# A change to a kernel

A Trainium2 kernel in raw Bass. Each change is traced through the code before it is run; then its result is given, and at the end why.

## The inputs

From the reference program:

~~~python
kernel_name = 'mk_recurrent_d1_jaxref_r8_f52d35'
~~~

The reference program's inputs, by name, type and shape:

~~~text
L0_attn_hidden_states: float32 [2, 1024, 512]
L0_attn_in_proj_w: float32 [512, 2048]
L0_attn_conv_w: float32 [1024, 4]
L0_attn_conv_b: float32 [1024]
L0_attn_x_proj_w: float32 [64, 1024]
L0_attn_dt_proj_w: float32 [1024, 32]
L0_attn_dt_bias: float32 [1024]
L0_attn_A_log: float32 [1024, 16]
L0_attn_D_param: float32 [1024]
L0_attn_out_proj_w: float32 [512, 1024]
L0_attn_dt_ln_w: float32 [32]
L0_attn_B_ln_w: float32 [16]
L0_attn_C_ln_w: float32 [16]
L0_ffn_gate_q: int32 [1376, 512]
L0_ffn_gate_scale: float32 [1376]
L0_ffn_gate_A: float32 [512, 32]
L0_ffn_gate_B: float32 [32, 1376]
L0_ffn_up_q: int32 [1376, 512]
L0_ffn_up_scale: float32 [1376]
L0_ffn_up_A: float32 [512, 32]
L0_ffn_up_B: float32 [32, 1376]
L0_ffn_down_q: int32 [512, 1376]
L0_ffn_down_scale: float32 [512]
L0_ffn_down_A: float32 [1376, 32]
L0_ffn_down_B: float32 [32, 512]
~~~

## The kernel

This version passes the check below. Parts that the changes do not touch are left out, as marked.

~~~python
from contextlib import ExitStack
import numpy as np
import concourse.bass as bass
from concourse import mybir
F32 = mybir.dt.float32
I32 = mybir.dt.int32
ALU = mybir.AluOpType
ACT = mybir.ActivationFunctionType
AX = mybir.AxisListType
P = 128
NB, L, H = 2, 1024, 512
D, NS, R, KC = 1024, 16, 32, 4
E = R + 2 * NS
I = 1376
IT = 12
IM = 116
HK, DB, TB = H // P, D // P, L // P
HALVES, DH = 2, DB // 2
CH = L // HALVES
JD = CH // P
LN_EPS, RMS_EPS = 1e-5, 1e-6
# ... lines 22 to 45 stand in the diff
        def sb(name, shape, dt=F32):
            return ctx.enter_context(nc.sbuf_tensor(name, shape, dt))
        def sem(name):
# ... lines 49 to 54 stand in the diff
        dt = sb("dt", [P, DH, L])
        dtx = sb("dtx", [P, DH, L])
        yT = sb("yT", [P, TB, DH * P])
        hb = sb("hb", [P, 2 * DH, L])
        ub = sb("ub", [P, 2, L])
        bn = sb("bn", [P, 2, L])
        hid = sb("hid", [P, IT, CH])
        w_dn = sb("w_dn", [P, IT, H])
        w_ts = sb("w_ts", [P, 2, 2 * HK * IM])
        th = sb("th", [P, 2, CH])
        ident = sb("ident", [P, P])
        cc = sb("cc", [P, DB, NCC])
# ... lines 67 to 73 left out
        tmp = hb
        wx = hb[:, DH, 0:DB * E].rearrange("p (k e) -> p k e", e=E)
        ssT = hb[0:E, DH + 1, :]
        wdt = hb[0:R, DH + 2, 0:D]
        sq = hb[:, DH + 3, 0:TB * E].rearrange("p (a e) -> p a e", e=E)
        xt = dt[:, :, :].rearrange("p i (s c) -> p (i s) c", c=H)
        gt = dtx[:, :, :].rearrange("p i (s c) -> p (i s) c", c=H)
        hid_flat = hid[:, :, :].rearrange("p a c -> p (a c)")
# ... lines 82 to 91 left out
        w_is = w_ts[:, :, 0:HK * P].rearrange("p t (k j) -> p t k j", k=HK)
        hc = cc[:, :, CW:CB + 1]
        negA = cc[:, :, AL:AL + NS]
        psA = ctx.enter_context(nc.psum_tensor("psA", [P, 2, L], F32))
        psT = ctx.enter_context(nc.psum_tensor("psT", [P, 2, 512], F32))
        psM = ctx.enter_context(nc.psum_tensor("psM", [P, 2, 512], F32))
# ... lines 98 to 108 left out
        s_wst = [sem("s_wst0"), sem("s_wst1")]
# ... lines 110 to 119 left out
        s_tfd = sem("s_Td_full")
        s_af = sem("s_A_free")
        s_mf = sem("s_M_free")
        s_w = [sem("s_w0"), sem("s_w1")]
        s_wp = sem("s_wp")
# ... lines 125 to 140 left out
        s_dtr = sem("s_dtr")
        s_abs = sem("s_abs")
        s_e = sem("s_e")
        s_e1 = sem("s_e1")
        s_ln = sem("s_ln")
        s_nd = sem("s_nd")
        s_rl = sem("s_rl")
        s_dt = sem("s_dt")
        s_dtx = sem("s_dtx")
        s_yz = sem("s_yz")
        s_B = [sem("s_B0"), sem("s_B1")]
        s_u = sem("s_u")
        s_a = sem("s_a")
        s_scan = sem("s_scan")
# ... lines 155 to 165 stand in the diff
        s_sp = sem("s_sp")
        s_o = sem("s_o")
        s_out = sem("s_out")
        CREDITS = {
            "vector": [(s_tdve, 2), (s_af, 2), (s_mf, 2), (s_deq, 2), (s_lrr, 3), (s_xc, 2), (s_scan, 2), (s_y, 1), (s_ybr, 1)],
# ... lines 171 to 177 stand in the diff
        def t_group(b, h, n, tb):
            return b * T_DVE + h * (NS * TB) + n * TB + tb
        def a_use(b, j):
            return b * A_USES + j
        def w_use(b, off):
# ... lines 183 to 198 stand in the diff
            return psM[:, 1, :] if use % 3 == 0 else psT[:, use % 3 - 1, :]
        def b_loads(b, h, pair):
            return b * (16 * HALVES * NS // 2) + (16 * (h * NS // 2 + 1)) + pair * 16
        def give_credits(engine, name):
            for s, n in CREDITS[name]:
                engine.sem_inc(s, n)
        def after_wait(engine):
            engine.sem_inc(s_past, 1)
        block = ctx.enter_context(nc.Block())
        @block.sync
        def _(sp):
# ... lines 210 to 212 left out
            def load_small():
                sp.dma_start(wx, w_x).then_inc(s_wx, 16)
                sp.dma_start(wdt, w_dt).then_inc(s_wdt, 16)
            def load_w_in(b, m):
                sp.wait_ge(s_wp, w_use(b, m) + 1)
                sp.dma_start(w_is[:, m % 2, :, :], w_in[m]).then_inc(s_w[m % 2], 16)
            def load_q(it):
# ... lines 220 to 223 left out
                else:
                    sp.dma_start(qs[0:IM, t, 0:H], dn_q[it - IT]).then_inc(s_q[t], 16)
# ... lines 226 to 229 left out
            sp.dma_start(scales[:, 0:2 * IT * IM], gu_s.to_broadcast([P, 2 * IT * IM])).then_inc(s_fc, 16)
            sp.dma_start(scales[:, 2 * IT * IM:], dn_s.to_broadcast([P, H])).then_inc(s_fc, 16)
# ... lines 232 to 239 left out
            for b in range(NB):
                for m in range(DB):
                    if m + 2 < DB:
                        load_w_in(b, m + 2)
                    if b == 0:
                        for it in range(PT * m + 2, min(PT * m + PT + 2, 2 * IT)):
                            load_q(it)
                sp.wait_ge(s_tact, t_use(b, TB + 2) + 2)
                sp.dma_start(ss_rows[b], ssT).then_inc(s_bst, 16)
                sp.wait_ge(s_bst, 16 * b + 16)
                after_wait(sp)
                for h in range(HALVES):
# ... lines 252 to 308 stand in the diff
                    load_small()
                    sp.wait_ge(s_yb, blk(b, HALVES, 0))
                    load_x(b + 1)
                    load_w_in(b + 1, 0)
                    load_w_in(b + 1, 1)
                with sp.Fori(0, TB) as tb:
                    sp.wait_ge(s_o, b * TB + tb + 1)
                    sp.dma_start(out[b, bass.ts(tb, P), :], xt[:, tb, :]).then_inc(s_out, 16)
            sp.wait_ge(s_out, NB * TB * 16 + 16)
        @block.gpsimd
        def _(pool):
# ... lines 320 to 324 left out
            def layer_norm(b):
                pool.wait_ge(s_nm, b + 1)
                after_wait(pool)
                for tb in range(TB):
                    pool.tensor_scalar(yT[:, tb, :], yT[:, tb, :], rs[:, tb:tb + 1], nm[:, tb:tb + 1],
                                       ALU.mult, ALU.add).then_inc(s_xn, 1)
            layer_norm(0)
            for b in range(NB):
                for h in range(HALVES):
                    for i in range(DH):
                        k = blk(b, h, i)
                        pool.wait_ge(s_dt, k + 1)
                        pool.tensor_tensor(dtx[:, i, :], dt[:, i, :], xc[:, h * DH + i, :],
                                           ALU.mult).then_inc(s_dtx, 1)
                        if (h == 0 and i == 0) or (h > 0 and i == DH - 1):
                            pool.wait_ge(s_tfa, t_use(b, TB))
                            if h:
                                pool.wait_ge(s_yb, blk(b, h, 0))
                            after_wait(pool)
                            pool.memset(yT[:, :, :], 0.0).then_inc(s_yz, 1)
                    pool.wait_ge(s_dtx, blk(b, h, DH))
# ... lines 346 to 365 left out
        def _(act):
            give_credits(act, "scalar")
            def layer_norm(b):
                act.wait_ge(s_mv, b * TB + TB)
                act.activation(rs[:, :], mv[:, :, 1], ACT.Sqrt, bias=LN_EPS).then_inc(s_std, 1)
                for tb in range(TB):
                    act.wait_ge(s_tfa, t_use(b, tb) + 1)
                    act.activation(xnT[:, :, tb * P:(tb + 1) * P],
                                   psT[:, tb % 2, :].rearrange("p (k t) -> p k t", k=HK),
                                   ACT.Copy).then_inc(s_tact, 1)
            act.wait_ge(s_const, 32)
            act.activation(negA, negA, ACT.Exp).then_inc(s_negA, 1)
            layer_norm(0)
            for b in range(NB):
                def start_conv(m):
                    act.wait_ge(s_wp, w_use(b, m) + 3)
                    act.wait_ge(s_xc, b * DB + m + 1)
                    act.activation(tmp[:, m % 2, :], psA[:, m % 2, :], ACT.Identity,
                                   bias=hc[:, m, KC:KC + 1], scale=hc[:, m, KC - 1:KC]).then_inc(s_acc, 1)
                act.wait_ge(s_prep, 2)
                act.wait_ge(s_y, b * DB + 1)
                start_conv(0)
                for m in range(DB):
                    if m + 1 < DB:
                        start_conv(m + 1)
                    act.wait_ge(s_af, a_use(b, m) + 3)
                    act.activation(tmp[:, 2 + m % 2, :], tmp[:, m % 2, :], ACT.Tanh).then_inc(s_thc, 1)
                    if b == 0:
                        for it in range(PT * m, min(PT * (m + 1), IT)):
                            act.wait_ge(s_lrr, 2 * it + 5)
                            act.dma_start(w_gu[it], wf[:, it % 2, :]).then_inc(s_wst[it % 2], 16)
                v = psM[:, 0, :].rearrange("p (a e) -> p a e", e=E)
                act.wait_ge(s_xp, b + 1)
                act.activation(sq, v, ACT.Square).then_inc(s_sq, 1)
                act.activation(ssm[:, :, :], v, ACT.Copy).then_inc(s_xpr, 1)
                act.wait_ge(s_ms, 2 * b + 2)
                act.activation(ms[:, :, 0:1], ms[:, :, 0:1], ACT.Sqrt, bias=RMS_EPS, scale=1.0 / R).then_inc(s_rms, 1)
                act.activation(ms[:, :, 1:3], ms[:, :, 1:3], ACT.Sqrt, bias=RMS_EPS, scale=1.0 / NS).then_inc(s_rms, 1)
# ... lines 404 to 481 stand in the diff
            def layer_norm(b, tb):
                pe.wait_ge(s_xn, b * TB + tb + 1)
                pe.wait_ge(s_tact, t_use(b, tb) + 1)
                for k in range(HK):
                    mm = pe.transpose(psT[:, tb % 2, k * P:(k + 1) * P], yT[:, tb, k * P:(k + 1) * P], ident[:, :])
                mm.then_inc(s_tfa, 1)
            def in_proj(t, dst):
                for c in range(2):
                    for k in range(HK):
                        mm = pe.matmul(psA[:, dst, c * 512:(c + 1) * 512], w_is[:, t, k, :],
                                       xnT[:, k, c * 512:(c + 1) * 512], start=(k == 0), stop=(k == HK - 1))
                return mm
            def low_rank(it):
                if it < IT:
                    for gu in range(2):
                        use = 2 * it + gu
                        pe.wait_ge(s_lrr, use + 1)
                        at = (it * 2 + gu) * IM
                        for k in range(HK):
                            mm = pe.matmul(lr_bank(use)[:, k * IM:(k + 1) * IM],
                                           at_gu[:, gu * H + k * P:gu * H + (k + 1) * P], b_gu[:, at:at + IM],
                                           start=True, stop=True)
                        mm.then_inc(s_lr, 1)
                else:
# ... lines 506 to 508 left out
                    pe.matmul(lr_bank(use)[0:IM, :], at_dn[:, at:at + IM], b_dn, start=True, stop=True).then_inc(s_lr, 1)
# ... lines 510 to 512 left out
            for b in range(NB):
                pe.wait_ge(s_tact, t_use(b, TB) + 2)
                def x_part(m):
                    pe.wait_ge(s_w[m % 2], landed(b, m))
                    pe.wait_ge(s_af, a_use(b, m) + 1)
                    in_proj(m % 2, m % 2).then_inc(s_wp, 1)
                def x_proj(k):
                    pe.wait_ge(s_xc, b * DB + k + 3)
                    for tb in range(TB):
                        mm = pe.matmul(psM[:, 0, tb * E:(tb + 1) * E], xc[:, k, tb * P:(tb + 1) * P], wx[:, k, :],
# ... lines 523 to 528 left out
                pe.wait_ge(s_mf, b * M_USES + 2)
                for m in range(DB):
                    if m + 1 < DB:
# ... lines 532 to 537 left out
                x_proj(DB - 1).then_inc(s_xp, 1)
# ... lines 539 to 541 left out
                for t in range(2):
                    pe.wait_ge(s_tact, t_use(b, TB + t) + 1)
                    after_wait(pe)
                    for a in range(TB // 2):
                        mm = pe.transpose(psT[0:E, t, a * P:(a + 1) * P], ssm[:, t * TB // 2 + a, :], ident[:, :])
                    mm.then_inc(s_tfa, 1)
                pe.wait_ge(s_tact, t_use(b, TB + 2) + 2)
                for h in range(HALVES + 1):
                    def dt_proj(i):
                        if i == 0:
                            pe.wait_ge(s_wdt, b * 48 + 16 + 32 * h)
# ... lines 553 to 578 stand in the diff
                            if h:
                                pe.wait_ge(s_ybr, blk(b, h, 0) + 1)
                        pe.wait_ge(s_tdve, t_group(b, h, n, tb) + 1)
                        for i in range(DH):
                            mm = pe.transpose(psT[:, tb % 2, i * P:(i + 1) * P],
                                              hb[:, t * DH + i, tb * P:(tb + 1) * P], ident[:, :])
                        mm.then_inc(s_tfd, 1)
                    def gate_up(n, t, q, land):
                        gu = q // 2
                        if q == 0:
                            pe.wait_ge(s_w[t], land)
                        if q % 2 == 0:
                            pe.wait_ge(s_mf, m_half(b, h, 2 * n + gu) + 1)
                        for k in range(2 * (q % 2), 2 * (q % 2) + 2):
                            at = (gu * HK + k) * IM
                            mm = pe.matmul(psM[0:IM, gu, :], w_ts[:, t, at:at + IM],
# ... lines 595 to 635 stand in the diff
                    if b + 1 < NB and tb >= TB // 2:
                        layer_norm(b + 1, 2 * tb - TB)
# ... lines 638 to 643 stand in the diff
        @block.vector
        def _(dve):
            give_credits(dve, "vector")
            def stt(out, in0, scalar, in1, op0, op1):
                return dve.scalar_tensor_tensor(out=out, in0=in0, scalar=scalar, in1=in1, op0=op0, op1=op1)
            psT_row = psT[:, :, :].rearrange("p a c -> p (a c)")
# ... lines 650 to 656 left out
            def scale_shift(b):
# ... lines 658 to 660 left out
                stt(nm[:, :], mv[:, :, 0], -1.0, rs[:, :], ALU.mult, ALU.mult).then_inc(s_nm, 1)
            def ffn_weights(it):
                t = it % 2
                dve.wait_ge(s_q[t], 16 * (it // 2) + 16)
                if it < IT:
                    dve.wait_ge(s_wst[t], 16 * (it // 2) + 16)
                    for gu in range(2):
                        sl = slice(gu * HK * IM, (gu + 1) * HK * IM)
                        at = (2 * it + gu) * IM
                        scale = scales[:, at:at + IM].rearrange("p (k i) -> p k i", k=1).to_broadcast([P, HK, IM])
# ... lines 671 to 674 left out
                    for gu in range(2):
# ... lines 676 to 678 left out
                        stt(w, lr_bank(use)[:, 0:HK * IM], LR_SCALE, w, ALU.mult, ALU.add).then_inc(s_lrr, 1)
# ... lines 680 to 696 left out
            for b in range(NB):
                def conv(m, t):
                    dve.wait_ge(s_acc, b * DB + m + 1)
                    for k in range(KC - 2, -1, -1):
                        lag = KC - 1 - k
                        if k < KC - 2:
                            dve.wait_ge(s_tap, b * (2 * DB) + 2 * m + lag - 1)
                        ins = stt(tmp[:, t, lag:L], psA[:, t, 0:L - lag], hc[:, m, k:k + 1], tmp[:, t, lag:L],
                                  ALU.mult, ALU.add)
                        ins.then_inc(s_tap if k else s_af, 1)
                def conv_silu(m, t):
                    dve.wait_ge(s_thc, b * DB + m + 1)
                    stt(xc[:, m, :], tmp[:, 2 + t, :], 1.0, tmp[:, t, :], ALU.add, ALU.mult).then_inc(s_xc, 1)
                for m in range(DB):
# ... lines 711 to 718 left out
                dve.tensor_reduce(ms[:, :, 0:1], sq[:, :, 0:R], AX.X, ALU.add).then_inc(s_ms, 1)
                dve.tensor_reduce(ms[:, :, 1:3], sq[:, :, R:E].rearrange("p a (g n) -> p a g n", g=2), AX.X,
                                  ALU.add).then_inc(s_ms, 1)
# ... lines 722 to 725 left out
                for g, (lo, hi) in enumerate([(0, R), (R, R + NS), (R + NS, E)]):
                    dve.tensor_tensor(ssm[:, :, lo:hi], ssm[:, :, lo:hi],
                                      ms[:, :, g:g + 1].to_broadcast([P, TB, hi - lo]), ALU.mult).then_inc(s_sn1, 1)
                dve.wait_ge(s_sn1, 3 * b + 3)
                dve.tensor_tensor(ssm[:, :, :], ssm[:, :, :],
                                  lnw[:, :].rearrange("p (a e) -> p a e", a=1).to_broadcast([P, TB, E]), ALU.mult
                                  ).then_inc(s_sn, 1)
                for h in range(HALVES + 1):
                    def softplus(i):
# ... lines 735 to 757 stand in the diff
                        dve.tensor_tensor_scan(hb[:, t * DH + i, :], psA[:, i % 2, :], ub[:, i % 2, :], 0.0,
                                               ALU.mult, ALU.add).then_inc(s_scan, 1)
                    def add_y(n, tb, first):
                        dve.wait_ge(s_tfd, t_group(b, h, n, tb) + 1)
                        if not first:
                            dve.wait_ge(s_tdve, t_group(b, h, n - 1, tb) + 3)
# ... lines 764 to 817 stand in the diff
                    stt(gt[:, tb, :], psM[:, tb % 2, :], 0.5, gt[:, tb, :], ALU.mult, ALU.mult).then_inc(s_mf, 1)
                    if b + 1 < NB and tb == 0:
                        statistics(b + 1)
                    if b + 1 < NB and tb == 1:
                        scale_shift(b + 1)
def kernel(**inputs):
# ... lines 824 to 827 left out
    def pad(a, axis):
        width = [(0, 0)] * a.ndim
        width[axis] = (0, IT * IM - I)
        return np.pad(a, width)
    def per_channel(a):
        return a.reshape(DB, P, -1).transpose(1, 0, 2)
    def ffn_in(q):
        return pad(q, 0).reshape(IT, IM, HK, P).transpose(0, 3, 2, 1)
    A, F = "L0_attn_", "L0_ffn_"
    gu = ("gate", "up")
    data = {
        "x": arr(A + "hidden_states"),
        "w_in": arr(A + "in_proj_w").reshape(HK, P, 2 * DB, P).transpose(2, 1, 0, 3),
# ... lines 841 to 856 left out
    args = [nc.dram_tensor(n, a.shape, mybir.dt.from_np(a.dtype), kind="ExternalInput").ap() for n, a in data.items()]
    args.append(nc.dram_tensor("out_dram", (NB, L, H), F32, kind="ExternalOutput").ap())
# ... lines 859 to 861 left out
~~~

## The check

Each version is built for the chip and then run in the instruction-level simulator with its race detector on. The run must end, and the outputs must be finite and agree with the reference within bounds. A version can fail by a data race, a semaphore race, a deadlock, NaN or inf, wrong values, a read of memory that it has not written, or a refusal by the build. The simulator fills memory that was never written with NaN and refuses most reads of bytes that still belong to an earlier tile.

## Change 1, to the kernel above

~~~diff
--- before.py
+++ after.py
@@ -22,24 +22,34 @@
 Q_ZERO, Q_STEP, LR_SCALE = 7.5, 0.005, 0.02
 CW, CB, DTB, DP, AL = 0, KC, KC + 1, KC + 2, KC + 3
 NCC = AL + NS
-FILL = 4
-MIX = [("z", 0), ("z", 1), ("g", 0), ("z", 2), ("g", 1), ("z", 3), ("g", 2), ("g", 3)]
-W_USES = 2 * DB + HALVES * IT
-FILL_AT = [[[], [0], [1], [2]], [[], [0], [1], [2]]]
-def w_z(h, i):
-    return DB + IT + MIX.index(("z", i)) if h == 0 else W_USES - DH + i
-def w_g(h, n):
-    if h == 0:
-        return DB + n
-    return DB + IT + (MIX.index(("g", n)) if n < FILL else DH + n)
+W_HALF = IT + DH
+W_USES = DB + HALVES * W_HALF
+FILL = 2
+LATE = IT - FILL
+STEPS = [("z", i, s) for i in range(DH) for s in range(2 * HK)] + [("d", j, s) for j in range(CH // P)
+                                                                  for s in range(IT)]
+QUARTERS = 4 * (NS - LATE)
+def steps_of(p):
+    return STEPS[len(STEPS) * p // QUARTERS:len(STEPS) * (p + 1) // QUARTERS]
+def ends(p):
+    done = []
+    for kind, i, s in steps_of(p):
+        if kind == "z" and s % HK == HK - 1:
+            done.append(("z", i, s // HK))
+        if kind == "d" and s == IT - 1:
+            done.append(("d", i, 0))
+    return done
+SP_LATE = ([("B", LATE), ("Z", 0), ("B", LATE + 1), ("Z", 1), ("B", LATE + 2), ("z", 0, 0), ("Z", 2), ("z", 0, 1),
+            ("B", LATE + 3), ("z", 1, 0), ("Z", 3), ("z", 1, 1), ("z", 2, 0), ("B", LATE + 4), ("z", 2, 1),
+            ("z", 3, 0), ("B", LATE + 5), ("z", 3, 1), ("d", 0, 0), ("d", 1, 0), ("back",), ("d", 2, 0), ("d", 3, 0)])
 T_ACT = TB + 2
 T_DVE = HALVES * NS * TB
 LR_USES = 3 * IT
 PT = 3
-A_USES = 2 * DB
-M_HALF = 2 * IT + JD
+A_USES = DB
+M_HALF = 2 * IT + 2 * DH + JD
+TH_HALF = DH + JD // 2
 M_USES = HALVES * M_HALF + TB
-DOWN = IT - FILL
 def build(nc, x, w_in, chan, w_x, w_dt, ln_w, w_out, gu_q, gu_s, gu_at, gu_b, dn_q, dn_s, dn_at, dn_b, out):
     ctx = ExitStack()
     with ctx:
@@ -49,6 +59,7 @@
             return ctx.enter_context(nc.semaphore(name))
         w_gu = nc.dram_tensor("w_gu_scratch", [IT, P, 2 * HK * IM], F32).ap()
         ss_rows = nc.dram_tensor("ss_rows_scratch", [NB, E, L], F32).ap()
+        z_rows = nc.dram_tensor("z_scratch", [NB, DB, P, L], F32).ap()
         g_rows = nc.dram_tensor("g_scratch", [NB, L, H], F32).ap()
         xnT = sb("xnT", [P, HK, L])
         xc = sb("xc", [P, DB, L])
@@ -155,11 +166,11 @@
         s_fg = sem("s_fg")
         s_fd = sem("s_fd")
         s_th = sem("s_th")
-        s_gst = [sem("s_gst0"), sem("s_gst1")]
+        s_ths = [sem("s_ths0"), sem("s_ths1")]
         s_yb = sem("s_yb")
         s_ybr = sem("s_ybr")
         s_zv = sem("s_zv")
-        s_thz = sem("s_thz")
+        s_zl = sem("s_zl")
         s_y = sem("s_y")
         s_wo = sem("s_wo")
         s_xg = sem("s_xg")
@@ -171,7 +182,7 @@
             "scalar": [(s_tact, 2), (s_wst[0], 16), (s_wst[1], 16)],
             "tensor": [(s_wp, 2)],
             "gpsimd": [(s_u, 8)],
-            "sync": [(s_gst[0], 16), (s_gst[1], 16), (s_out, 16)],
+            "sync": [(s_ths[0], 16), (s_ths[1], 16), (s_out, 16)],
         }
         def t_use(b, j):
             return b * T_ACT + j
@@ -183,16 +194,22 @@
             return b * W_USES + off
         def landed(b, off):
             return b * (8 * W_USES) + 16 * (off // 2 + 1)
+        def w_half(h, n):
+            return DB + h * W_HALF + n
         def m_half(b, h, j):
             return b * M_USES + h * M_HALF + j
         def unit(b, h, n, i):
             return b * (HALVES * NS * DH) + h * NS * DH + n * DH + i
-        def ffn(b, h, n):
-            return b * (HALVES * IT) + h * IT + n
+        def fg_use(b, h, n):
+            return b * (HALVES * W_HALF) + h * W_HALF + n
+        def m_late(b, h, kind, i, c):
+            return m_half(b, h, 2 * IT + (2 * i + c if kind == "z" else 2 * DH + i))
+        def th_done(b, h, kind, i, c):
+            return (b * HALVES + h) * (IT + 2 * DH + JD) + IT + (2 * i + c if kind == "z" else 2 * DH + i) + 1
+        def th_stored(b, h, n):
+            return 16 * ((b * HALVES + h) * TH_HALF + n + 2)
         def soft_tmp(i):
-            return (2, 3) if i % 2 == 0 else (DH, DH + 3)
-        def dt_buf(h, i):
-            return i % 2 if h == 0 else 0
+            return (hb[:, DH, :], hb[:, DH + 3, :]) if i % 2 == 0 else (ub[:, 0, :], ub[:, 1, :])
         def blk(b, h, i):
             return b * DB + h * DH + i
         def lr_bank(use):
@@ -252,57 +269,55 @@
                     def load_b(n, t):
                         sp.wait_ge(s_u, unit(b, h, n, 0) + 4)
                         sp.dma_start(bn[:, t, :], ss_rows[b, bass.ds(n + R, 1), :].to_broadcast([P, L])).then_inc(s_B[t], 16)
-                    def load_g(n, off):
+                    def load_g(n, off, t):
                         sp.wait_ge(s_wp, w_use(b, off) + 1)
                         sp.dma_start(w_ts[:, t, :], w_gu[n]).then_inc(s_w[t], 16)
-                    def load_z(hz, i):
-                        off = w_z(hz, i)
+                    def load_z(i):
+                        off = w_half(h, IT + i)
                         sp.wait_ge(s_wp, w_use(b, off) + 1)
-                        sp.dma_start(w_is[:, off % 2, :, :], w_in[DB + hz * DH + i]).then_inc(s_w[off % 2], 16)
-                    def store_gate(j):
-                        sp.wait_ge(s_mf, m_half(b, h, 2 * IT + j) + 3)
-                        sp.dma_start(g_rows[b, (h * JD + j) * P:(h * JD + j + 1) * P, :], th[:, j % 2, :]
-                                     ).then_inc(s_gst[j % 2], 16)
-                    if h == 0:
-                        if b == 0:
-                            for t in range(2):
-                                sp.wait_ge(s_wst[t], 16 + 16 * IT // 2)
-                            after_wait(sp)
-                        for n in range(FILL):
-                            t = w_g(h, n) % 2
-                            load_g(n, w_g(h, n))
-                    with sp.Fori(0, DOWN // 2) as g:
+                        sp.dma_start(w_is[:, off % 2, :, :], w_in[DB + h * DH + i]).then_inc(s_w[off % 2], 16)
+                    def store(kind, i, c):
+                        t = c if kind == "z" else i % 2
+                        sp.wait_ge(s_mf, m_late(b, h, kind, i, c) + 3)
+                        if kind == "z":
+                            place = z_rows[b, h * DH + i, :, c * CH:(c + 1) * CH]
+                        else:
+                            place = g_rows[b, (h * JD + i) * P:(h * JD + i + 1) * P, :]
+                        sp.dma_start(place, th[:, t, :]).then_inc(s_ths[t], 16)
+                    if b == 0 and h == 0:
+                        for t in range(2):
+                            sp.wait_ge(s_wst[t], 16 + 16 * IT // 2)
+                        after_wait(sp)
+                    for n in range(FILL):
+                        load_g(n, w_half(h, n), n % 2)
+                    with sp.Fori(0, LATE // 2) as g:
                         for t in range(2):
                             load_b(2 * g + t, t)
-                            load_g(2 * g + (FILL + t), 2 * g + (w_g(h, FILL) + t))
-                    for n in range(DOWN, NS):
-                        load_b(n, n % 2)
-                        if n < DOWN + 2:
-                            load_z(h, n - DOWN)
-                        if n >= DOWN + 4 and n % 2 == 0:
-                            store_gate((n - DOWN) // 2 - 2)
-                    store_gate(JD - 2)
-                    store_gate(JD - 1)
+                            load_g(2 * g + (FILL + t), 2 * g + (w_half(h, FILL) + t), t)
+                    for what in SP_LATE:
+                        if what[0] == "B":
+                            load_b(what[1], what[1] % 2)
+                        elif what[0] == "Z":
+                            load_z(what[1])
+                        elif what[0] == "back":
+                            sp.wait_ge(s_tfd, t_group(b, h, NS - 1, 0))
+                            for t in range(2):
+                                sp.wait_ge(s_ths[t], th_stored(b, h, DH - 1))
+                            for i in range(DH):
+                                sp.dma_start(hb[:, i, :], z_rows[b, h * DH + i]).then_inc(s_zl, 16)
+                        else:
+                            store(*what)
                     if h == 0:
                         sp.wait_ge(s_tfd, t_group(b, h, NS, 0))
                         sp.dma_start(wdt, w_dt).then_inc(s_wdt, 16)
                         sp.dma_start(ssT[0:R, :], ss_rows[b, 0:R, :]).then_inc(s_wdt, 16)
-                        for kind, i in MIX[2:]:
-                            if kind == "z":
-                                load_z(h, i)
-                            else:
-                                t = w_g(1, i) % 2
-                                load_g(i, w_g(1, i))
-                    else:
-                        load_z(h, 2)
-                        load_z(h, 3)
                 sp.wait_ge(s_fd, b * TB + TB)
                 sp.dma_start(hid[:, 0:DB, :], w_out).then_inc(s_wo, 16)
                 sp.wait_ge(s_a, unit(b, HALVES, 0, 0))
                 sp.dma_start(xt, x[b].rearrange("(a p) h -> p a h", p=P)).then_inc(s_xg, 16)
                 sp.wait_ge(s_u, unit(b, HALVES, 0, 0) + 8)
                 for t in range(2):
-                    sp.wait_ge(s_gst[t], b * (16 * TB // 2) + (16 * TB // 2 + 16))
+                    sp.wait_ge(s_ths[t], th_stored(b, HALVES - 1, TH_HALF - 1))
                 sp.dma_start(gt, g_rows[b].rearrange("(a p) h -> p a h", p=P)).then_inc(s_xg, 16)
                 if b + 1 < NB:
                     sp.wait_ge(s_tfd, t_group(b, HALVES, 0, 0))
@@ -404,78 +419,73 @@
                 for t in range(2):
                     act.wait_ge(s_tfa, t_use(b, TB + t) + 1)
                     act.activation(ssT[:, t * 512:(t + 1) * 512], psT[0:E, t, :], ACT.Copy).then_inc(s_tact, 1)
-                for h in range(HALVES + 1):
+                for h in range(HALVES):
                     def softplus(i):
                         k = blk(b, h, i)
                         e, w = soft_tmp(i)
+                        v = psA[:, i % 2, :]
                         bias = cc[:, h * DH + i, DTB:DTB + 1]
                         act.wait_ge(s_dtp, k + 1)
                         if i >= 2:
                             act.wait_ge(s_dt, k - 1)
-                        act.activation(tmp[:, e, :], psA[:, dt_buf(h, i), :], ACT.Abs, bias=bias).then_inc(s_abs, 1)
-                        act.activation(dt[:, i, :], psA[:, dt_buf(h, i), :], ACT.Relu, bias=bias).then_inc(s_dtr, 1)
+                        act.activation(e, v, ACT.Abs, bias=bias).then_inc(s_abs, 1)
+                        act.activation(dt[:, i, :], v, ACT.Relu, bias=bias).then_inc(s_dtr, 1)
                         act.wait_ge(s_abs, k + 1)
-                        act.activation(tmp[:, e, :], tmp[:, e, :], ACT.Exp, scale=-1.0).then_inc(s_e, 1)
+                        act.activation(e, e, ACT.Exp, scale=-1.0).then_inc(s_e, 1)
                         act.wait_ge(s_e, k + 1)
-                        act.activation(tmp[:, w, :], tmp[:, e, :], ACT.Identity, bias=1.0).then_inc(s_e1, 1)
+                        act.activation(w, e, ACT.Identity, bias=1.0).then_inc(s_e1, 1)
                         act.wait_ge(s_e1, k + 1)
                         act.wait_ge(s_nd, k + 1)
-                        act.activation(tmp[:, w, :], tmp[:, w, :], ACT.Ln).then_inc(s_ln, 1)
-                    def tanh_z(i):
-                        act.wait_ge(s_wp, w_use(b, w_z(h - 1, i)) + 3)
-                        if i >= 2:
-                            act.wait_ge(s_y, blk(b, h - 1, i))
-                        act.activation(tmp[:, i % 2, :], psA[:, 1, :], ACT.Tanh, scale=0.5).then_inc(s_thz, 1)
+                        act.activation(w, w, ACT.Ln).then_inc(s_ln, 1)
                     def decay(n, i):
                         act.wait_ge(s_scan, unit(b, h, n, i) + 1)
                         act.activation(psA[:, i % 2, :], dt[:, i, :], ACT.Exp,
                                        scale=negA[:, h * DH + i, bass.ds(n, 1)]).then_inc(s_a, 1)
                     def tanh_gate(n, t):
-                        act.wait_ge(s_fg, ffn(b, h, n) + 1)
+                        act.wait_ge(s_fg, fg_use(b, h, n) + 1)
                         act.activation(th[0:IM, t, :], psM[0:IM, 0, :], ACT.Tanh, scale=0.5).then_inc(s_th, 1)
-                    def tanh_down(j):
-                        act.wait_ge(s_fd, b * TB + h * JD + j + 1)
-                        if j < 2:
-                            act.wait_ge(s_mf, m_half(b, h, 2 * (IT - 2 + j) + 1) + 3)
+                    def tanh_late(kind, i, c):
+                        t = c if kind == "z" else i % 2
+                        if kind == "d":
+                            act.wait_ge(s_fd, b * TB + h * JD + i + 1)
+                        elif c == 0:
+                            act.wait_ge(s_fg, fg_use(b, h, IT + i) + 1)
                         else:
-                            act.wait_ge(s_gst[j % 2], b * (16 * TB // 2) + 16 * (h * JD // 2 + j // 2 + 1))
-                        act.activation(th[:, j % 2, :], psM[:, j % 2, :], ACT.Tanh, scale=0.5).then_inc(s_th, 1)
-                    if h == HALVES:
-                        for i in range(DH):
-                            tanh_z(i)
-                        if b + 1 < NB:
-                            layer_norm(b + 1)
-                        break
+                            act.wait_ge(s_wp, w_use(b, w_half(h, IT + i)) + 3)
+                        if kind == "z" and i == 0:
+                            act.wait_ge(s_mf, m_half(b, h, 2 * (IT - 2 + c) + 1) + 3)
+                        else:
+                            act.wait_ge(s_ths[t], th_stored(b, h, (i if kind == "z" else DH + i // 2) - 1))
+                        act.activation(th[:, t, :], psM[:, t, :], ACT.Tanh, scale=0.5).then_inc(s_th, 1)
                     for t in range(2):
-                        act.wait_ge(s_gst[t], b * (16 * TB // 2) + 16 * (h * JD // 2 + 1))
+                        act.wait_ge(s_ths[t], th_stored(b, h, -1))
                     if h == 0:
                         act.wait_ge(s_out, b * (TB * 16) + 16)
                     for i in range(DH):
                         softplus(i)
-                        if h:
-                            tanh_z(i)
-                        for n in FILL_AT[h][i]:
-                            tanh_gate(n, n % 2)
+                        if i == 1:
+                            tanh_gate(0, 0)
                     act.wait_ge(s_dt, blk(b, h, DH))
-                    if h:
-                        act.wait_ge(s_af, a_use(b, DB + h * DH) + 2)
                     for i in range(DH):
                         decay(0, i)
-                    tanh_gate(FILL - 1, (FILL - 1) % 2)
-                    with act.Fori(0, DOWN // 2) as g:
+                    tanh_gate(FILL - 1, FILL - 1)
+                    with act.Fori(0, LATE // 2) as g:
                         for t in range(2):
                             n = 2 * g + t
                             for i in range(DH):
                                 decay(n + 1, i)
                                 if i == 2:
                                     tanh_gate(n + FILL, t)
-                    for n in range(DOWN, NS):
-                        for i in range(DH):
-                            if n + 1 < NS:
-                                decay(n + 1, i)
-                            if i == 1 and n % 2 == 0 and n > DOWN:
-                                tanh_down((n - DOWN) // 2 - 1)
-                    tanh_down(JD - 1)
+                    for p in range(QUARTERS):
+                        if p + 4 < QUARTERS:
+                            decay(LATE + 1 + p // 4, p % 4)
+                        if p:
+                            for what in ends(p - 1):
+                                tanh_late(*what)
+                    for what in ends(QUARTERS - 1):
+                        tanh_late(*what)
+                if b + 1 < NB:
+                    layer_norm(b + 1)
         @block.tensor
         def _(pe):
             give_credits(pe, "tensor")
@@ -553,26 +563,20 @@
                             pe.wait_ge(s_af, a_use(b, DB) + 2)
                             if h:
                                 pe.wait_ge(s_scan, unit(b, h, 0, 0) + 2)
-                        elif h or i > 1:
-                            pe.wait_ge(s_dtr, blk(b, h, i) if h else blk(b, h, i - 1))
+                        if i > 1:
+                            pe.wait_ge(s_dtr, blk(b, h, i - 1))
                         m = (h * DH + i) * P
                         for c in range(2):
-                            mm = pe.matmul(psA[:, dt_buf(h, i), c * 512:(c + 1) * 512], wdt[:, m:m + P],
+                            mm = pe.matmul(psA[:, i % 2, c * 512:(c + 1) * 512], wdt[:, m:m + P],
                                            ssT[0:R, c * 512:(c + 1) * 512], start=True, stop=True)
                         mm.then_inc(s_dtp, 1)
-                    def back_and_z(i):
-                        off = w_z(h - 1, i)
+                    def turn_back(i):
                         pe.wait_ge(s_tdve, t_group(b, h, 0, 0) + 2)
                         pe.wait_ge(s_ybr, blk(b, h - 1, i) + 1)
                         for tb in range(TB):
                             mm = pe.transpose(psT[:, tb // 4, tb % 4 * P:(tb % 4 + 1) * P],
                                               yT[:, tb, i * P:(i + 1) * P], ident[:, :])
                         mm.then_inc(s_yb, 1)
-                        pe.wait_ge(s_w[off % 2], landed(b, off))
-                        pe.wait_ge(s_af, a_use(b, DB + (h - 1) * DH + i) + 2)
-                        if i == 0:
-                            pe.wait_ge(s_scan, unit(b, h, 0, 0) + 2)
-                        in_proj(off % 2, 1).then_inc(s_wp, 1)
                     def turn(n, t, tb):
                         if tb == 0:
                             pe.wait_ge(s_scan, unit(b, h, n, DH) + 2)
@@ -595,41 +599,53 @@
                                            xnT[:, k, h * CH:(h + 1) * CH], start=(k == 0), stop=(k == HK - 1))
                         if q % 2 == 1:
                             mm.then_inc(s_fg if gu == 0 else s_wp, 1)
-                    def down(j, q):
-                        if q == 0:
-                            pe.wait_ge(s_mf, m_half(b, h, 2 * IT + j) + 1)
-                        if q == 7 and j == 0:
+                    def z_part(i, step):
+                        off = w_half(h, IT + i)
+                        c, k = divmod(step, HK)
+                        if step == 0:
+                            pe.wait_ge(s_w[off % 2], landed(b, off))
+                        if k == 0:
+                            pe.wait_ge(s_mf, m_late(b, h, "z", i, c) + 1)
+                        mm = pe.matmul(psM[:, c, :], w_is[:, off % 2, k, :], xnT[:, k, c * 512:(c + 1) * 512],
+                                       start=(k == 0), stop=(k == HK - 1))
+                        if k == HK - 1:
+                            mm.then_inc(s_fg if c == 0 else s_wp, 1)
+                    def down(j, k):
+                        if k == 0:
+                            pe.wait_ge(s_mf, m_late(b, h, "d", j, 0) + 1)
+                        if k == IT - 1 and j == 0:
                             pe.wait_ge(s_mf, m_half(b, h, 2 * IT - 1) + 3)
-                        for k in range(IT * q // 8, IT * (q + 1) // 8):
-                            mm = pe.matmul(psM[:, j % 2, :], hid[0:IM, k, j * P:(j + 1) * P], w_dn[0:IM, k, :],
-                                           start=(k == 0), stop=(k == IT - 1))
-                        if q == 7:
+                        mm = pe.matmul(psM[:, j % 2, :], hid[0:IM, k, j * P:(j + 1) * P], w_dn[0:IM, k, :],
+                                       start=(k == 0), stop=(k == IT - 1))
+                        if k == IT - 1:
                             mm.then_inc(s_fd, 1)
                     if h == HALVES:
                         for i in range(DH):
-                            back_and_z(i)
+                            turn_back(i)
                         break
                     for i in range(DH):
                         dt_proj(i)
                         if h:
-                            back_and_z(i)
-                        for n in FILL_AT[h][i] + [FILL - 1] * (i == DH - 1):
-                            off = w_g(h, n)
+                            turn_back(i)
+                        if i % 2 == 1:
                             for q in range(4):
-                                gate_up(n, off % 2, q, landed(b, off))
-                    with pe.Fori(0, DOWN // 2) as g:
+                                gate_up(i // 2, i // 2, q, landed(b, w_half(h, i // 2)))
+                    with pe.Fori(0, LATE // 2) as g:
                         for t in range(2):
                             for q in range(4):
                                 turn(2 * g + t, t, 2 * q)
                                 turn(2 * g + t, t, 2 * q + 1)
-                                gate_up(2 * g + (FILL + t), t, q, landed(b, w_g(h, FILL)) + 16 * g)
-                    for n in range(DOWN, NS):
-                        for q in range(4):
-                            turn(n, n % 2, 2 * q)
-                            turn(n, n % 2, 2 * q + 1)
-                            down((n - DOWN) // 2, 4 * (n % 2) + q)
+                                gate_up(2 * g + (FILL + t), t, q, landed(b, w_half(h, FILL)) + 16 * g)
+                    for p in range(QUARTERS):
+                        n, q = LATE + p // 4, p % 4
+                        turn(n, n % 2, 2 * q)
+                        turn(n, n % 2, 2 * q + 1)
+                        for kind, i, step in steps_of(p):
+                            if kind == "z":
+                                z_part(i, step)
+                            else:
+                                down(i, step)
                 pe.wait_ge(s_wo, 16 * b + 16)
-                pe.wait_ge(s_y, DB * b + DB + 1)
                 if b + 1 < NB:
                     pe.wait_ge(s_ybr, blk(b, HALVES, 0) + 1)
                 for tb in range(TB):
@@ -638,6 +654,8 @@
                         layer_norm(b + 1, 2 * tb - TB + 1)
                     pe.wait_ge(s_mf, m_half(b, HALVES, 0) + tb + 1)
                     for k in range(DB):
+                        if tb == 0:
+                            pe.wait_ge(s_y, b * DB + k + 2)
                         mm = pe.matmul(psM[:, tb % 2, :], xc[:, k, tb * P:(tb + 1) * P], hid[:, k, :],
                                        start=(k == 0), stop=(k == DB - 1))
                     mm.then_inc(s_sp, 1)
@@ -735,23 +753,19 @@
                         k = blk(b, h, i)
                         e, w = soft_tmp(i)
                         dve.wait_ge(s_e1, k + 1)
-                        stt(tmp[:, e, :], tmp[:, w, :], -1.0, tmp[:, e, :], ALU.add, ALU.subtract).then_inc(s_nd, 1)
+                        stt(e, w, -1.0, e, ALU.add, ALU.subtract).then_inc(s_nd, 1)
                         dve.wait_ge(s_nd, k + 1)
                         dve.wait_ge(s_ln, k + 1)
-                        dve.tensor_tensor(tmp[:, e, :], tmp[:, w, :], tmp[:, e, :], ALU.subtract).then_inc(s_rl, 1)
+                        dve.tensor_tensor(e, w, e, ALU.subtract).then_inc(s_rl, 1)
                         dve.wait_ge(s_rl, k + 1)
-                        dve.tensor_tensor(dt[:, i, :], dt[:, i, :], tmp[:, e, :], ALU.add).then_inc(s_dt, 1)
-                    def add_dx(i):
+                        dve.tensor_tensor(dt[:, i, :], dt[:, i, :], e, ALU.add).then_inc(s_dt, 1)
+                    def finish_y(i):
                         k, m = blk(b, h - 1, i), (h - 1) * DH + i
                         dve.wait_ge(s_yb, k + 1)
                         stt(xc[:, m, :], xc[:, m, :], cc[:, m, DP:DP + 1], psT_row, ALU.mult, ALU.add).then_inc(s_ybr, 1)
-                    def gate_z(i):
-                        k, m, v = blk(b, h - 1, i), (h - 1) * DH + i, tmp[:, i % 2, :]
-                        dve.wait_ge(s_thz, k + 1)
-                        stt(v, v, 1.0, psA[:, 1, :], ALU.add, ALU.mult).then_inc(s_af, 1)
+                        dve.wait_ge(s_zl, 16 * blk(b, h, 0))
                         dve.wait_ge(s_ybr, k + 2)
-                        dve.wait_ge(s_af, a_use(b, DB + (h - 1) * DH + i) + 3)
-                        stt(xc[:, m, :], xc[:, m, :], 0.5, v, ALU.mult, ALU.mult).then_inc(s_y, 1)
+                        stt(xc[:, m, :], xc[:, m, :], 0.5, tmp[:, i, :], ALU.mult, ALU.mult).then_inc(s_y, 1)
                     def scan(n, t, i):
                         dve.wait_ge(s_a, unit(b, h, n, i) + 1)
                         dve.wait_ge(s_u, unit(b, h, n, i) + 9)
@@ -764,54 +778,58 @@
                         stt(yT[:, tb, :], psT[:, tb % 2, :], ssm[:, tb, bass.ds(n + (R + NS), 1)], yT[:, tb, :],
                             ALU.mult, ALU.add).then_inc(s_tdve, 1)
                     def silu_gate(n, t):
-                        dve.wait_ge(s_th, b * (HALVES * NS) + h * NS + n + 1)
+                        dve.wait_ge(s_th, (b * HALVES + h) * (IT + 2 * DH + JD) + n + 1)
                         stt(th[0:IM, t, :], th[0:IM, t, :], 1.0, psM[0:IM, 0, :], ALU.add, ALU.mult).then_inc(s_mf, 1)
                     def hidden(n, t):
-                        dve.wait_ge(s_wp, w_use(b, w_g(h, n) if isinstance(n, int) else n + (w_g(h, FILL) - FILL)) + 3)
+                        dve.wait_ge(s_wp, w_use(b, n + w_half(h, 0)) + 3)
                         dve.wait_ge(s_mf, m_half(b, h, 2 * n) + 3)
                         stt(hid[0:IM, n, :], th[0:IM, t, :], 0.5, psM[0:IM, 1, :], ALU.mult, ALU.mult).then_inc(s_mf, 1)
-                    def silu_down(j):
-                        dve.wait_ge(s_th, b * (HALVES * NS) + (h * NS + IT + j + 1))
-                        stt(th[:, j % 2, :], th[:, j % 2, :], 1.0, psM[:, j % 2, :], ALU.add, ALU.mult).then_inc(s_mf, 1)
-                    def slot(n, t, first=False, last=False, gate=None, up=None, dn=None):
+                    def silu_late(kind, i, c):
+                        t = c if kind == "z" else i % 2
+                        dve.wait_ge(s_th, th_done(b, h, kind, i, c))
+                        stt(th[:, t, :], th[:, t, :], 1.0, psM[:, t, :], ALU.add, ALU.mult).then_inc(s_mf, 1)
+                    def slot(n, t, first=False, gate=None, up=None):
                         for i in range(DH):
-                            if not last:
-                                scan(n + 1, 1 - t, i)
+                            scan(n + 1, 1 - t, i)
                             add_y(n, 2 * i, first)
-                            if i == DH - 1 and gate is not None:
+                            if i == DH - 1:
                                 silu_gate(gate, t)
                             add_y(n, 2 * i + 1, first)
-                            if i == 0 and up is not None:
+                            if i == 0:
                                 hidden(up, 1 - t)
-                            if i == 1 and dn is not None:
-                                silu_down(dn)
                     if h == HALVES:
                         for i in range(DH):
-                            add_dx(i)
-                            gate_z(i)
+                            finish_y(i)
                         break
                     for i in range(DH):
-                        if h:
-                            add_dx(i)
                         softplus(i)
                         if h:
-                            gate_z(i)
-                        for n in FILL_AT[h][i]:
-                            silu_gate(n, n % 2)
-                            hidden(n, n % 2)
+                            finish_y(i)
+                        if i == 1:
+                            silu_gate(0, 0)
+                            hidden(0, 0)
                     dve.wait_ge(s_yz, b * HALVES + h + 1)
                     for i in range(DH):
                         scan(0, 0, i)
-                    silu_gate(FILL - 1, (FILL - 1) % 2)
+                    silu_gate(FILL - 1, FILL - 1)
                     slot(0, 0, first=True, gate=FILL, up=FILL - 1)
-                    with dve.Fori(0, DOWN // 2 - 1) as g:
+                    with dve.Fori(0, LATE // 2 - 1) as g:
                         slot(2 * g + 1, 1, gate=2 * g + (FILL + 1), up=2 * g + FILL)
                         slot(2 * g + 2, 0, gate=2 * g + (FILL + 2), up=2 * g + (FILL + 1))
-                    slot(DOWN - 1, 1, gate=IT - 1, up=IT - 2)
-                    slot(DOWN, 0, up=IT - 1)
-                    for n in range(DOWN + 1, NS):
-                        slot(n, n % 2, last=(n == NS - 1), dn=None if n % 2 else (n - DOWN) // 2 - 1)
-                    silu_down(JD - 1)
+                    slot(LATE - 1, 1, gate=IT - 1, up=IT - 2)
+                    for p in range(QUARTERS):
+                        n, q = LATE + p // 4, p % 4
+                        if n + 1 < NS:
+                            scan(n + 1, 1 - n % 2, q)
+                        add_y(n, 2 * q, False)
+                        if p:
+                            for what in ends(p - 1):
+                                silu_late(*what)
+                        add_y(n, 2 * q + 1, False)
+                        if p == 0:
+                            hidden(IT - 1, 1)
+                    for what in ends(QUARTERS - 1):
+                        silu_late(*what)
                 dve.wait_ge(s_xg, 32 * b + 32)
                 for tb in range(TB):
                     dve.wait_ge(s_sp, b * TB + tb + 1)
~~~

### Trace

1. Hunks in order.
 - Constants: FILL 2, LATE 10, 80 STEPS over QUARTERS 24, W_HALF 16, W_USES 40, A_USES 8, M_HALF 36, TH_HALF 6, M_USES 80.
 - DRAM: `z_rows`. Semaphores: `s_ths` replaces `s_gst`, `s_zl` replaces `s_thz`.
 - Index helpers; softplus temporaries move to hb[4], hb[7] and `ub`.
 - SP: SP_LATE order, z and gate stores from `th`, z read back into hb[0..3].
 - ACT: `tanh_late`, no `tanh_z`, decays by quarter.
 - PE: `z_part` into psM, `down` by step, `turn_back`, `s_y` wait per k.
 - DVE: `finish_y`, `silu_late`, quarter loop.

2. Do the increments match the strides? s_wp per batch: 8 x parts, then per half 12 gate/up and 4 z, so 8+32=40. s_fg: 12+4=16 per half. s_mf per half: 24+8+4=36, plus 8 output tiles, 80. s_th: 24 per half. s_ths per slot: four z stores and two d stores, 6. s_af: 8 convolutions only. All agree.

3. Weight slots. `w_half(0,0)`=8, so parity of off equals parity of n, and of i for z (off 20+i). `landed(0,8)`=80: four x loads and one gate load, 16 each. In the Fori, `landed(b, w_half(h, FILL))`=96 plus 16g; at g=4 it is 160, off 18, and landed(18)=160. The last load is n=8+2+1=11. Each load waits `w_use(b, off) + 1`; with 2 credits, use off-2 is complete.

4. psM slots. z(0,0) is j=24: the wait is 25, hence 23 real increments, through silu_gate(11), the last reader of bank 0. z(0,1), j=25, waits for hidden(11). z(1,0) waits for silu of z(0,0). d0, j=32, waits through z(3,0). The next half's gate 0 waits through d2, its up part through d3. DVE issues hidden(11) at p=0 and z(0,0) at p=2, so increment order matches j.

5. Steps by quarter: p0 has 0..2, p1 3..5, p2 6..9. z ends fall at p 1,2,3,4,5,7,8,9 and d ends at 13,16,20,23. The last trip covers 76..79, closing d3, handled by the trailing `ends(QUARTERS - 1)` on ACT and DVE alike.

6. Can SP_LATE hold back a B load that a store needs? z(2,1) ends at p7 and its silu runs at p8, after scan(13,0). B13 was issued before it. z(3,1) has silu at p10 and also needs only row 13. d0 has silu at p14, which uses row 14, already issued. d1 has silu at p17, scan(15), and B15 precedes it. Z2 needs z(0,1) matmuls at p2 and is read at p5. Z3 needs use z1, finished at p4, and is read at p7. "back" needs turns of n=14 and precedes d2. No cycle appears.

7. ACT decays: the Fori ends with decay(10,·); p=0 gives decay(11,0), p=19 gives decay(15,3). DVE runs scan(11,0) at p=0 through scan(15,3) at p=19. Tanh for p-1 on ACT precedes decay p+1, and PE quarter p-1 needs scans, add_y, the silu steps behind its `s_mf` waits and the weight loads of step 6, all from before, so this pairing progresses.

8. `th` reuse. tanh z(0,c) waits hidden(10+c). tanh z(i,c) waits `th_stored(i-1)`; d0 and d1 wait for z3's stores, d2 for d0's. May "back", waiting 16*5 on s_ths[0], be met by a mix of z3 and d0 increments? d0's store waits its silu, which waits its tanh, which waits the same 80. Thus z3 has landed in full before d0 starts. The DMA page's warning about two transfers in flight on one semaphore is answered by that chain. At the half start, `th_stored(b, h, -1)` covers all six earlier stores.

9. Read-back. hb[0..3] was last read by turn(14); `s_tfd >= t_group(b,h,15,0)` covers it, and n=15 uses hb[4..7]. Stores to z_rows are awaited first. `finish_y` waits s_zl at 64, then 128, then 192, then 256: totals of all loads so far, with no later load started. scan(0) of the next half overwrites hb[0..3] after finish_y, whose reads are covered by the next block's softplus waits on `s_nd` and `s_rl` and, for block 3, by the scan's `s_u` wait, since Pool had waited on `s_scan` for a scan behind finish_y(3). For the next batch, convolution writes wait `s_y >= 9`, with credit 1. The value is (tanh(z/2)+1)z, and 0.5 is applied in finish_y; the arithmetic holds.

10. hb[4], hb[7] at softplus(0). wx was read by x_proj, sq by reductions whose s_ms ACT awaited. In half 1, dt_proj(0) waits s_wdt, whose DMAs followed all 128 turns. hb[5] and hb[6] are untouched.

11. `ub` as temporary. In half 1, dt_proj(0) waits `s_scan >= unit(b,1,0,0)+2`, so every scan reading ub is over before ACT writes it. Pool writes ub only after `s_dtx` for all four blocks, hence after s_dt of block 3. At batch 0 one question remains: lines 82 to 91 define qs and wf in reused buffers. The last `w_gu` stores are awaited by SP only; softplus(1) has no such wait. If wf lay in ub, that write would be unordered. Those lines are left out, so this stays open, not a finding.

12. psA. dt_proj(2) rewrites bank pair 0 after s_dtr of block 0; decay(0,·) follows all s_dt. The next batch's x_part waits s_af; prior scans were awaited by turn(15,·,0). psT: turn_back waits all add_y and the prior s_ybr; turn(0) waits blk(b,h,0)+1, and so does the next layer norm.

13. Output projection: `s_y >= b*DB + k + 2` at tb 0 is block k finished; later tb inherit it on PE. w_out enters hid after all s_fd. The gate load waits 16*13=208, credit plus 12 stores. DMA shapes are [128,512] and [128,1024] on both sides, matmul outputs 512 fp32 in one bank.

14. Weighing: every printed chain closes. The riskiest new access is the read-back into hb[0..3], closed by `sp.wait_ge(s_tfd, t_group(b, h, NS - 1, 0))` and the s_ths waits. The residual doubt is a data race on ub against the unseen staging buffer. The forecast is a pass.

Verdict before the run: it passes the check (chance of passing: 68 in 100).

### Result

The version passed the check.

## Why change 1 passed

A near version failed with a semaphore race:

~~~text
SemaphoreRace: DVE (I-6933) waits for semaphore $169 s_zl >= 80, which can be met by SP (I-352) (incremented it to 80) and also by SP (I-355) (incremented it to 128): on hardware the wait may pass after either.
~~~

From that version to this one:

~~~diff
--- before.py
+++ after.py
@@ -764,5 +764,5 @@
                         dve.wait_ge(s_yb, k + 1)
                         stt(xc[:, m, :], xc[:, m, :], cc[:, m, DP:DP + 1], psT_row, ALU.mult, ALU.add).then_inc(s_ybr, 1)
-                        dve.wait_ge(s_zl, 16 * k + 16)
+                        dve.wait_ge(s_zl, 16 * blk(b, h, 0))
                         dve.wait_ge(s_ybr, k + 2)
                         stt(xc[:, m, :], xc[:, m, :], 0.5, tmp[:, i, :], ALU.mult, ALU.mult).then_inc(s_y, 1)
~~~

The place most easily broken is the z read-back into `hb[:, i, :]`. SP issues four loads back to back, all adding 16 to `s_zl`, with no wait between them.

The near version waited `16 * k + 16`, one load per `finish_y`. With b=0, second half's z, i=0: k=4, so 80. The count was 64 after the first half's loads and reaches 128 after the next four. The message says 80 can be met by I-352 or by I-355, so it does not show which row has landed. The DMA page states the same rule: two DMAs in flight on one semaphore can fill each other's count, and only the full sum proves landing. The DMA engines finish independently.

This version waits `16 * blk(b, h, 0)`: 64, 128, 192, 256, the total of every load issued so far. No later load can add to it, because the next group starts only after the next half's turns. The wait of 16 in the first half would look equally ambiguous; why the message names 80 is not shown.

The reads before the load are closed by `t_group(b, h, NS - 1, 0)`, and the DRAM rows by `th_stored(b, h, DH - 1)`.

The trace in hindsight. The forecast was right. Step 9 decided it: it recounted `s_zl` at 64, 128, 192 and 256, as totals of all loads so far with no later one started, which is exactly what the near version broke. Step 8 made the same argument for `s_ths`. Step 14 names the read-back as the riskiest access but cites only the waits before the load, leaving out the `s_zl` wait of step 9. Step 11 rested on left-out lines 82 to 91; the pass settles for the checker its doubt about a staging buffer in `ub`, not for the chip.

To carry over. When several DMAs issued together increment one semaphore, check that each consumer waits for the total of all issued so far, and that no later load can start before that wait passes or before the loads it counts have landed.
